# Pacing of the token scatter DMAs over two semaphores, and batched loading of the per-page expert numbers on the tensor engine

A Trainium2 kernel in raw Bass, reviewed for correctness before it was run.

## The reference

~~~python
import numpy as np
import jax
import jax.numpy as jnp
def _softmax(x, axis=-1):
    return jax.nn.softmax(x, axis=axis)
def _gelu(x):
    return jax.nn.gelu(x, approximate=True)
def _silu(x):
    return jax.nn.silu(x)
def _sigmoid(x):
    return jax.nn.sigmoid(x)
def _layernorm(x, axis=-1, eps=1e-05):
    m = jnp.mean(x, axis=axis, keepdims=True)
    v = jnp.var(x, axis=axis, keepdims=True)
    return (x - m) / jnp.sqrt(v + eps)
def _scatter_add(tgt, idx, src, axis=0):
    return tgt.at[idx].add(src)
def _segment_sum(src, seg, n):
    return jax.ops.segment_sum(src, seg, n)
kernel_name = 'mk_sandwich_d1_jaxref_r8_a65bbf'
def setup_inputs(seed: int=0):
    np.random.seed(seed)
    _w = jnp.asarray
    def _L0_attn_setup():
        import math
        import jax, jax.numpy as jnp
        import numpy as np
        D_MODEL = 256
        NUM_HEADS = 16
        D_HEAD = D_MODEL // NUM_HEADS
        THETA = 10000.0
        def _rope_tables(seq_len, d_head):
            idx = jnp.arange(0, d_head, 2, dtype=jnp.float32)
            inv_freq = THETA ** (-idx / d_head)
            angles = jnp.arange(seq_len, dtype=jnp.float32)[:, None] * inv_freq[None, :]
            return (jnp.cos(angles), jnp.sin(angles))
        def _apply_rope(x, cos, sin):
            B, H, S, d = x.shape
            xp = x.reshape(B, H, S, d // 2, 2)
            xe, xo = (xp[..., 0], xp[..., 1])
            rot = jnp.stack([xe * cos - xo * sin, xe * sin + xo * cos], axis=-1)
            return rot.reshape(B, H, S, d)
        key = jax.random.key(seed)
        k_x, k_q, k_k, k_v, k_o = jax.random.split(key, 5)
        std = math.sqrt(2.0 / (D_MODEL + D_MODEL))
        x = jax.random.normal(k_x, (4, 256, D_MODEL), dtype=jnp.float32)
        Wq = jax.random.normal(k_q, (D_MODEL, D_MODEL), dtype=jnp.float32) * std
        Wk = jax.random.normal(k_k, (D_MODEL, D_MODEL), dtype=jnp.float32) * std
        Wv = jax.random.normal(k_v, (D_MODEL, D_MODEL), dtype=jnp.float32) * std
        Wo = jax.random.normal(k_o, (D_MODEL, D_MODEL), dtype=jnp.float32) * std
        return {'x': x, 'Wq': Wq, 'Wk': Wk, 'Wv': Wv, 'Wo': Wo}
    _L0_attn_in = _L0_attn_setup()
    def _L0_ffn_setup():
        import jax, jax.numpy as jnp
        import numpy as np
        B, S, H = (4, 128, 256)
        E, K, I, SI = (16, 4, 176, 704)
        def _silu_mul(gu, inter):
            return jax.nn.silu(gu[:, :inter]) * gu[:, inter:]
        key = jax.random.key(seed)
        ks = jax.random.split(key, 7)
        s = 0.02
        return {'hidden_states': jax.random.normal(ks[0], (B, S, H), jnp.float32), 'gate_w': jax.random.normal(ks[1], (E, H), jnp.float32) * s, 'expert_gate_up': jax.random.normal(ks[2], (E, 2 * I, H), jnp.float32) * s, 'expert_down': jax.random.normal(ks[3], (E, H, I), jnp.float32) * s, 'shared_gate_up': jax.random.normal(ks[4], (2 * SI, H), jnp.float32) * s, 'shared_down': jax.random.normal(ks[5], (H, SI), jnp.float32) * s, 'shared_gate_vec': jax.random.normal(ks[6], (1, H), jnp.float32) * s}
    _L0_ffn_in = _L0_ffn_setup()
    _d = {'L0_attn_x': _L0_attn_in['x'], 'L0_attn_Wq': _L0_attn_in['Wq'], 'L0_attn_Wk': _L0_attn_in['Wk'], 'L0_attn_Wv': _L0_attn_in['Wv'], 'L0_attn_Wo': _L0_attn_in['Wo'], 'L0_ffn_gate_w': _L0_ffn_in['gate_w'], 'L0_ffn_expert_gate_up': _L0_ffn_in['expert_gate_up'], 'L0_ffn_expert_down': _L0_ffn_in['expert_down'], 'L0_ffn_shared_gate_up': _L0_ffn_in['shared_gate_up'], 'L0_ffn_shared_down': _L0_ffn_in['shared_down'], 'L0_ffn_shared_gate_vec': _L0_ffn_in['shared_gate_vec']}
    _x0 = _d['L0_attn_x']
    _d['L0_attn_x'] = jax.random.normal(jax.random.fold_in(jax.random.key(seed), 1), (4, 512, 256), dtype=_x0.dtype)
    del _x0
    return _d
def reference(L0_attn_x, L0_attn_Wq, L0_attn_Wk, L0_attn_Wv, L0_attn_Wo, L0_ffn_gate_w, L0_ffn_expert_gate_up, L0_ffn_expert_down, L0_ffn_shared_gate_up, L0_ffn_shared_down, L0_ffn_shared_gate_vec):
    def _L0_attn_ref(x, Wq, Wk, Wv, Wo):
        import math
        import jax, jax.numpy as jnp
        import numpy as np
        D_MODEL = 256
        NUM_HEADS = 16
        D_HEAD = D_MODEL // NUM_HEADS
        THETA = 10000.0
        def _rope_tables(seq_len, d_head):
            idx = jnp.arange(0, d_head, 2, dtype=jnp.float32)
            inv_freq = THETA ** (-idx / d_head)
            angles = jnp.arange(seq_len, dtype=jnp.float32)[:, None] * inv_freq[None, :]
            return (jnp.cos(angles), jnp.sin(angles))
        def _apply_rope(x, cos, sin):
            B, H, S, d = x.shape
            xp = x.reshape(B, H, S, d // 2, 2)
            xe, xo = (xp[..., 0], xp[..., 1])
            rot = jnp.stack([xe * cos - xo * sin, xe * sin + xo * cos], axis=-1)
            return rot.reshape(B, H, S, d)
        B, S, D = x.shape
        H, dh = (NUM_HEADS, D_HEAD)
        def proj(W):
            y = jnp.einsum('bsi,oi->bso', x, W)
            return y.reshape(B, S, H, dh).transpose(0, 2, 1, 3)
        q, k, v = (proj(Wq), proj(Wk), proj(Wv))
        cos, sin = _rope_tables(S, dh)
        q = _apply_rope(q, cos, sin)
        k = _apply_rope(k, cos, sin)
        scores = jnp.einsum('bhqd,bhkd->bhqk', q.astype(jnp.float32), k.astype(jnp.float32)) / math.sqrt(dh)
        causal = jnp.tril(jnp.ones((S, S), dtype=bool))
        scores = jnp.where(causal, scores, jnp.finfo(jnp.float32).min)
        probs = jax.nn.softmax(scores, axis=-1).astype(v.dtype)
        attn = jnp.einsum('bhqk,bhkd->bhqd', probs, v)
        attn = attn.transpose(0, 2, 1, 3).reshape(B, S, D)
        return jnp.einsum('bsi,oi->bso', attn, Wo)
    def _L0_ffn_ref(hidden_states, gate_w, expert_gate_up, expert_down, shared_gate_up, shared_down, shared_gate_vec):
        import jax, jax.numpy as jnp
        import numpy as np
        B, S, H = (4, 128, 256)
        E, K, I, SI = (16, 4, 176, 704)
        def _silu_mul(gu, inter):
            return jax.nn.silu(gu[:, :inter]) * gu[:, inter:]
        orig_shape = hidden_states.shape
        x = hidden_states.reshape(-1, H)
        router_logits = x @ gate_w.T
        routing_probs = jax.nn.softmax(router_logits.astype(jnp.float32), axis=-1)
        topk_w, topk_idx = jax.lax.top_k(routing_probs, K)
        topk_w = topk_w / topk_w.sum(axis=-1, keepdims=True)
        topk_w = topk_w.astype(x.dtype)
        combine = (jax.nn.one_hot(topk_idx, E, dtype=x.dtype) * topk_w[..., None]).sum(1)
        shared = _silu_mul(x @ shared_gate_up.T, SI) @ shared_down.T
        shared = shared * jax.nn.sigmoid(x @ shared_gate_vec.T)
        def step(acc, ew):
            w_gu, w_d, cw = ew
            h = _silu_mul(x @ w_gu.T, I)
            return (acc + h @ w_d.T * cw[:, None], None)
        acc0 = jnp.zeros_like(x)
        sparse, _ = jax.lax.scan(step, acc0, (expert_gate_up, expert_down, combine.T))
        return (shared + sparse).reshape(orig_shape)
    x = L0_attn_x
    x = x + _layernorm(_L0_attn_ref(_layernorm(x, axis=-1), L0_attn_Wq, L0_attn_Wk, L0_attn_Wv, L0_attn_Wo), axis=-1)
    x = x + _layernorm(_L0_ffn_ref(_layernorm(x, axis=-1), L0_ffn_gate_w, L0_ffn_expert_gate_up, L0_ffn_expert_down, L0_ffn_shared_gate_up, L0_ffn_shared_down, L0_ffn_shared_gate_vec), axis=-1)
    return x
_drawn_inputs = setup_inputs
def setup_inputs(seed=0):
    import zlib
    import numpy as np
    out = dict(_drawn_inputs(seed))
    spreads = {}
    factors = {}
    for name, (base, spread) in spreads.items():
        noise = np.random.default_rng([zlib.crc32(name.encode()), seed]).standard_normal(out[name].shape)
        drawn = base * np.exp(spread * noise) if base else spread * noise
        out[name] = jnp.asarray(drawn.astype(out[name].dtype))
    for name, factor in factors.items():
        out[name] = (out[name] * factor).astype(out[name].dtype)
    return out
~~~

## The kernel before

This version passed the check below.

Parts that the change does not touch are left out, as marked.

~~~python
from contextlib import ExitStack
import concourse.bass as bass
from concourse import mybir
P = 128
B, S, D = 4, 512, 256
H, DH = 16, 16
TB = S // P
NT = B * TB
KT = D // P
E, K, I, SI = 16, 4, 176, 704
EPS = 1e-5
SLOTS = 6
SR = SLOTS * DH
MR = 3
QR = SR + MR
OCT = 8
QUAD = 4
GC = E + 1
GU = 2 * KT * P
SH = -(-SI // P)
LCOLS = KT * 2 * I + D
SCOLS = LCOLS + D
WCOLS = SCOLS + LCOLS
PAGES = (B * S * K - E) // P + E
ORDER_S = [0, B - 1, 1, 2]
XIN, YOUT, STORE_LAG = 4, 4, 8
NEG = -1e30
ALU = mybir.AluOpType
ACT = mybir.ActivationFunctionType
AX = mybir.AxisListType
F32 = mybir.dt.float32
F32R = mybir.dt.float32r
BF16 = mybir.dt.bfloat16
Q_HI, Q_MID, Q_LOW = slice(0, 3), slice(3, 6, 2), 4
K_HI, K_MID, K_LOW = slice(2, 5), slice(0, 6, 5), 1
SLOT_HI, SLOT_MID = 2, 5
MAXU = [(0, 0, 8, 4), (1, 0, 4, 2), (1, 4, 4, 2)] + [(i, h, 2, 1) for i in (2, 3) for h in range(0, OCT, 2)]
SCU = [(0, 0, 2), (0, 2, 2), (1, 0, 2), (1, 2, 2), (2, 0, 4), (3, 0, 4)]
SC_LAST = [1, 3, 4, 5]
A_USERS = {"max": "D", "mturn": "A", "score": "A", "norm": "D", "turn1": "AD"}
P_USERS = {"turn": "AD", "qk": "D", "v": "A", "stack": "A"}
M_USERS = {"wo": "A", "turn2": "AD", "logit": "A", "lturn": "D"}
P_KINDS = {"xn", "turn", "qk", "v", "rot", "high", "split", "stack"}
M_KINDS = {"wo", "stat", "add", "xn2", "turn2", "logit", "lturn"}
def users_of(item):
    if item[0] == "stack" and item[2] == 3:
        return "D"
    return A_USERS.get(item[0]) or M_USERS.get(item[0]) or P_USERS.get(item[0], "")
def apart(eng):
    eng.nop(nofuse=True)
ORDER = [
    ("xn", 0), ("max", 0, 0), ("max", 0, 1), ("max", 0, 2), ("max", 0, 3), ("max", 0, 4), ("max", 0, 5), ("xn", 1),
    ("max", 0, 6), ("max", 0, 7), ("turn", 0), ("max", 0, 8), ("max", 0, 9), ("qk", 0), ("max", 0, 10), ("turn", 1),
    ("msplit", 0), ("wo",), ("max", 1, 0), ("xn", 2), ("qk", 1), ("xn", 3), ("mturn", 0), ("rot", 0), ("max", 1, 1),
    ("high", 0), ("vmove",), ("rot", 1), ("max", 1, 2), ("v", 0), ("high", 1), ("max", 1, 3), ("split", 0),
    ("turn", 2), ("score", 0, 0), ("score", 0, 1), ("stat",), ("v", 1), ("score", 0, 2), ("turn", 3),
    ("score", 0, 3), ("qk", 2), ("max", 1, 4), ("pv", 0, 0), ("stack", 0, 0), ("max", 1, 5), ("stack", 0, 1),
    ("score", 0, 4), ("pv", 0, 1), ("split", 1), ("score", 0, 5), ("v", 2), ("score", 1, 0), ("score", 1, 1),
    ("add",), ("pv", 0, 2), ("stack", 0, 2), ("score", 1, 2), ("pv", 0, 3), ("score", 1, 3), ("copy", 0),
    ("pv", 1, 0), ("rot", 2), ("stack", 0, 3), ("stack", 1, 0), ("score", 1, 4), ("max", 1, 6), ("max", 1, 7),
    ("high", 2), ("stack", 1, 1), ("max", 1, 8), ("max", 1, 9), ("pv", 1, 1), ("max", 1, 10), ("msplit", 1),
    ("stack", 1, 2), ("xn2",), ("score", 1, 5), ("qk", 3), ("pv", 1, 2), ("rot", 3), ("mturn", 1), ("pv", 1, 3),
    ("norm", 0), ("copy", 1), ("turn2",), ("v", 3), ("split", 2), ("stack", 1, 3), ("high", 3), ("score", 2, 0),
    ("logit",), ("score", 2, 1), ("score", 2, 2), ("stack", 2, 0), ("score", 2, 3), ("pv", 2, 0), ("score", 2, 4),
    ("split", 3), ("stack", 2, 1), ("norm", 1), ("pv", 2, 1), ("score", 2, 5), ("score", 3, 0), ("score", 3, 1),
    ("pv", 2, 2), ("pv", 2, 3), ("score", 3, 2), ("score", 3, 3), ("stack", 2, 2), ("pv", 3, 0), ("score", 3, 4),
    ("score", 3, 5), ("stack", 2, 3), ("copy", 2), ("pv", 3, 1), ("turn1", 0), ("stack", 3, 0), ("pv", 3, 2),
    ("pv", 3, 3), ("norm", 2), ("copy", 3), ("stack", 3, 1), ("norm", 3), ("stack", 3, 2), ("stack", 3, 3),
    ("lturn",), ("turn1", 1),
]
AP_ORDER = [
    ("xn", 0), ("xn", 1), ("max", 0, 0), ("max", 0, 1), ("max", 0, 2), ("max", 0, 3), ("max", 0, 4), ("max", 0, 5),
# ... lines 73 to 89 left out
P_ORDER = [
# ... lines 91 to 97 left out
AM_ORDER = [
# ... lines 99 to 111 left out
class Segment:
    def __init__(self, items, start):
# ... lines 114 to 116 left out
        for item in items:
# ... lines 118 to 125 left out
            self.upto[item] = dict(n)
            self.order[ring].append(item)
        self.total = n
    def at(self, kind, item):
# ... lines 130 to 132 left out
FREE = {"a": 0, "aA": 1, "aD": 1, "p": 0, "pA": 0, "pD": 0}
A_RING, P_RING = 2, 2
def segments():
    start, out = FREE, []
    for items in [P_ORDER, AP_ORDER] + [ORDER] * (B - 2) + [AM_ORDER]:
        seg = Segment(items, start)
        assert seg.total["a"] % A_RING == 0 and seg.total["p"] % P_RING == 0
        start = seg.after()
        out.append(seg)
    return out
def attention_block(nc, t, x_in, wqkv_in, wo_in, gw_in, rope_in):
    with ExitStack() as ctx:
        def sb(name, shape, dt=F32):
            return ctx.enter_context(nc.sbuf_tensor(name, shape, dt))
        def sem(name):
            return ctx.enter_context(nc.semaphore(name))
        a_ps = ctx.enter_context(nc.psum_tensor("a_ps", [P, A_RING, 2, 512], F32))
        a16 = a_ps[:].rearrange("p r b n -> p r (b n)").bitcast(BF16)
        p_ps = ctx.enter_context(nc.psum_tensor("p_ps", [P, P_RING, 512], F32))
        p16 = p_ps[:].bitcast(BF16)
        att_ps = ctx.enter_context(nc.psum_tensor("att_ps", [P, 2, 512], F32))
# ... lines 154 to 162 left out
        QT = sb("QT", [P, 2, H, S], BF16)
        KTt = sb("KTt", [P, 2, H, S], BF16)
        V = sb("V", [P, TB, H, 2 * DH])
# ... lines 166 to 261 left out
        def _(sp):
# ... lines 263 to 271 left out
            sp.dma_start(t["xs"].rearrange("(n p) d -> p n d", p=P),
                         zeros[:].unsqueeze(1).to_broadcast([P, PAGES, D])).then_inc(t["xs_zeroed"], 16)
            def emit(seg, item, a, p, m):
                kind = item[0]
# ... lines 276 to 284 left out
        def _(pool):
# ... lines 286 to 308 left out
            def emit(seg, item, a, p, m):
                kind = item[0]
                if kind == "rot":
                    s = item[1]
                    pool.wait_ge(p_dve, seg.at("pD", ("qk", s)))
                    pool.tensor_tensor(rot[:, s % 2, :], rot[:, s % 2, :], rest[:, s % 2, :],
                                       ALU.add).then_inc(roped, 1)
                    if a is None and s == TB - 1:
                        scales(1)
                elif kind == "split":
# ... lines 319 to 321 left out
                    for h, low in ((0, Q_LOW), (H, K_LOW)):
                        pool.tensor_tensor(sk[:, h:h + H, low, :], r[:, h:h + H, :], sk[:, h:h + H, SLOT_MID, :],
                                           ALU.subtract).then_inc(low_ready, 1)
                elif kind == "vmove" and a == 0:
                    before = [it[0] for it in seg.items[:seg.items.index(item)]]
                    pool.wait_ge(roped, TB + before.count("rot"))
# ... lines 328 to 346 left out
        def _(act):
# ... lines 348 to 350 left out
            def emit(seg, item, a, p, m):
# ... lines 352 to 356 left out
                elif kind == "v":
                    wait_unit(act, seg, item)
                    if item[1] == 0 and a is not None:
                        act.wait_ge(v_moved, a + 1)
                    nc.scalar.copy(Vn[:, item[1]], heads(p_ps[:, unit(seg, item), 0:D])).then_inc(p_act, 1)
                elif kind == "high":
# ... lines 363 to 367 left out
                    for h, where in ((0, Q_HI), (H, K_HI)):
                        src = r[:, h:h + H, :].unsqueeze(2).to_broadcast([P, H, 3, DH])
                        nc.scalar.copy(sk[:, h:h + H, where, :], src).then_inc(high_ready, 1)
                    if a is None and s == TB - 1:
                        act.wait_ge(mix_in_sem, 32)
                        nc.scalar.copy(wo_hi[:], ws_wo).then_inc(w_hi, 1)
                        nc.scalar.copy(gw_hi[:], ws_gw).then_inc(w_hi, 1)
                elif kind == "stack" and "A" in users_of(item):
                    move_stack(act, nc.scalar.copy, p_act, seg, item, p)
                elif kind == "vmove":
# ... lines 378 to 422 left out
        def _(dve):
# ... lines 424 to 448 left out
            def emit(seg, item, a, p, m):
                kind = item[0]
                if kind == "xn":
# ... lines 452 to 454 left out
                    row = p * TB + s
                    if s == 0 and a is not None:
                        dve.wait_ge(root_ready, 2)
                    xr, mean, scale = x_all[:, row, :], mv[:, row, 0:1], rs[:, row:row + 1]
                    nc.vector.tensor_scalar(xn[:, s % 2, :], xr, mean, scale, ALU.subtract,
                                            ALU.mult).then_inc(xn_ready, 1)
                    if a is None and s == 1:
                        dve.wait_ge(w_hi, 1)
                        weights_low(wqkv_lo, ws_qkv, wqkv_hi)
# ... lines 464 to 485 left out
                elif kind == "split":
# ... lines 487 to 492 left out
                    for h, where in ((0, Q_MID), (H, K_MID)):
                        src = r[:, h:h + H, :].unsqueeze(2).to_broadcast([P, H, 2, DH])
                        nc.vector.tensor_copy(sk[:, h:h + H, where, :], src).then_inc(mid_ready, 1)
                    if a is None and s == 1:
                        statistics(1)
                    if a is None and s == 3:
                        dve.wait_ge(w_hi, 3)
                        weights_low(wo_lo, ws_wo, wo_hi)
                        weights_low(gw_lo, ws_gw, gw_hi)
                elif kind == "stack" and "D" in users_of(item):
                    move_stack(dve, nc.vector.tensor_copy, p_dve, seg, item, p)
                elif kind == "max":
# ... lines 505 to 580 left out
        def _(pe):
# ... lines 582 to 596 left out
            def emit(seg, item, a, p, m):
# ... lines 598 to 606 left out
                elif kind in ("qk", "v"):
                    s = item[1]
                    pe.wait_ge(p_act, seg.at("pA", ("turn", s)))
                    pe.wait_ge(p_dve, seg.at("pD", ("turn", s)))
                    if a is None and s == 0:
                        pe.wait_ge(w_lo, 1)
                    r = take(seg, item)
# ... lines 614 to 627 left out
                elif kind == "max":
                    g, u = item[1:]
                    if g == 0 and u == 0:
                        pe.wait_ge(p_act, seg.start["pA"])
                        pe.wait_ge(p_dve, seg.start["pD"])
# ... lines 633 to 637 left out
                    for n in range(nh):
                        h = g * OCT + h0 + n
                        o = (n % hb) * w
                        nc.tensor.matmul(a_ps[:, r, n // hb, o:o + w], QT[0:SR, a % 2, h, i * P:(i + 1) * P],
                                         KTt[0:SR, a % 2, h, 0:w], start=True, stop=False, skip_group_check=True)
                        ins = nc.tensor.matmul(a_ps[:, r, n // hb, o + w - P:o + w], ident16[:], causal[:],
                                               start=False, stop=True, skip_group_check=True)
                    ins.then_inc(a_ready, 1)
                elif kind == "mturn":
# ... lines 647 to 666 left out
                elif kind == "pv":
# ... lines 668 to 675 left out
                    for n in range(QUAD):
                        u = next(u for u, (jj, h0, nh) in enumerate(SCU) if jj == j and h0 <= n < h0 + nh)
                        o = (n - SCU[u][1]) * w
                        ins = nc.tensor.matmul(att_ps[32 * n:32 * n + 32, q % 2, j * P:S], V[:, j, q * QUAD + n, :],
# ... lines 680 to 731 left out
def products(nc, out, left, right, first, last):
    for i, (l, r) in enumerate(((0, 0), (0, 1), (1, 0))):
        ins = nc.tensor.matmul(out, left[l], right[r], start=first and i == 0, stop=last and i == 2)
    return ins
def ffn_block(nc, t, wsh_in, wex_in, cst_in, cst16_in, out):
    with ExitStack() as ctx:
        def sb(name, shape, dt=F32):
            return ctx.enter_context(nc.sbuf_tensor(name, shape, dt))
        def sem(name):
            return ctx.enter_context(nc.semaphore(name))
        def pb(name, shape):
            return ctx.enter_context(nc.psum_tensor(name, shape, F32))
# ... lines 744 to 762 left out
        ctx.enter_context(nc.sbuf_tensor("w_rest", [P, w_top - nc.sbuf_base], mybir.dt.uint8))
# ... lines 764 to 794 left out
        key = sb("key", [P, NT, E])
        idx = sb("idx", [P, NT, K], mybir.dt.uint32)
        wk = sb("wk", [P, NT, K])
        cnt = sb("cnt", [P, 2, E])
        cmp = sb("cmp", [P, E, E])
        pages = sb("pages", [P, 2, E])
        fresh = sb("fresh", [P, E])
        cum = sb("cum", [P, 2, E + E // 2])
        ends = sb("ends", [P, 2, E])
        delta = sb("delta", [P, 3, E])
        late = sb("late", [P, 3, TB, E])
        tbl = sb("tbl", [P, 4])
        tbl16 = sb("tbl16", [P, 1], BF16)
        tab = sb("tab", [1, P], mybir.dt.int32)
        stats = sb("ystats", [P, TB, 6])
        mv = sb("ymv", [P, TB, 2])
        rs = sb("yrs", [P, TB])
        shift = sb("yshift", [P, TB])
        power = sb("ypower", [P, TB])
        wo_ready = sem("wo_ready")
        mix_copied = sem("mix_copied")
        fm_step = sem("fm_step")
        fm_var = sem("fm_var")
        fm_eps = sem("fm_eps")
        fm_root = sem("fm_root")
        fm_normed = sem("fm_normed")
        x2_turned = sem("x2_turned")
        x2_hi = sem("x2_hi")
        x2_lo = sem("x2_lo")
        logT_ready = sem("logT_ready")
        logT_copied = sem("logT_copied")
        logit_turned = sem("logit_turned")
        logit_ready = sem("logit_ready")
        const_set = sem("mconst_set")
        cst_in_sem = sem("cst_in_sem")
        step_done = sem("mstep_done")
        centred = sem("centred")
        exp_ready = sem("exp_ready")
        mask_ready = sem("mask_ready")
        rank_ready = sem("rank_ready")
        rank_read = sem("rank_read")
        idx_ready = sem("idx_ready")
        tbl_ready = sem("tbl_ready")
        tab_turned = sem("tab_turned")
        tab_ready = sem("tab_ready")
        scattered = sem("scattered")
        stage_in = [sem(f"stage_in{i}") for i in range(2)]
        shi_done = sem("shi_done")
        slo_done = sem("slo_done")
        ehi_done = sem("ehi_done")
        elo_done = sem("elo_done")
        w_ready = sem("w_ready")
        gate_ready = sem("gate_ready")
        up_ready = sem("up_ready")
        silu_done = sem("silu_done")
        hid_done = sem("hid_done")
        hid_hi_done = sem("hid_hi_done")
        hid_lo_done = sem("hid_lo_done")
        down_done = sem("down_done")
        y_copied = sem("y_copied")
        ysh_stored = [sem(f"ysh_stored{i}") for i in range(2)]
        h_zeroed = sem("h_zeroed")
        xin_in = [sem(f"xin_in{i}") for i in range(XIN)]
        r_turned = sem("r_turned")
        r_xhi = sem("r_xhi")
        r_xlo = sem("r_xlo")
        r_gu = sem("r_gu")
        r_silu = sem("r_silu")
        r_h = sem("r_h")
        r_hturned = sem("r_hturned")
        r_hhi = sem("r_hhi")
        r_hlo = sem("r_hlo")
        r_down = sem("r_down")
        r_y = sem("r_y")
        y_stored = [sem(f"y_stored{i}") for i in range(YOUT)]
        total_in = sem("total_in")
        got_in = [sem(f"got_in{i}") for i in range(NT)]
        c_step = sem("c_step")
        y_var = sem("y_var")
        y_eps = sem("y_eps")
        y_root = sem("y_root")
        y_out = sem("y_out")
        out_stored = sem("out_stored")
        PARTS = (slice(0, (B - 1) * TB), last_rows)
        NSTEP = B * SH
        LATE_X = 4
        RANK0, RANK1, TABLE = 5, 12, 15
        NEXT_X = {LATE_X: 1, 9: 2, 14: 3}
        block = ctx.enter_context(nc.Block())
        @block.sync
        def _(sp):
            def load_stage(i, src, cols):
                sp.dma_start(stage[:, i % 2, 0:cols], src).then_inc(stage_in[i % 2], 16)
            load_stage(0, wsh_in[0], GU + D)
            load_stage(1, wsh_in[1], GU + D)
            sp.dma_start(cst[:], cst_in).then_inc(cst_in_sem, 16)
            sp.dma_start(cst16[:], cst16_in).then_inc(cst_in_sem, 16)
            for i in range(2, SH):
                sp.wait_ge(slo_done, i - 1)
                load_stage(i, wsh_in[i], GU + D)
            def expert(e):
                if e < 2:
                    sp.wait_ge(slo_done, SH - 1 + e)
                else:
                    sp.wait_ge(w_ready, e - 1)
                load_stage(SH + e, wex_in[e], SCOLS)
            def store_shared(i):
                sp.wait_ge(y_copied, i + 1)
                b = ORDER_S[i]
                sp.dma_start(ysh[:, b * TB:(b + 1) * TB, :], yst[:, i % 2]).then_inc(ysh_stored[i % 2], 16)
            expert(0)
            expert(1)
            for i in range(B - 1):
                store_shared(i)
            for e in range(2, early):
                expert(e)
            expert(early)
            expert(early + 1)
            store_shared(B - 1)
            sp.wait_ge(scattered, 16 * NT * K)
            sp.wait_ge(x2_turned, B)
            rest = list(range(early + 2, E))
            for p in range(PAGES):
                if p >= XIN:
                    sp.wait_ge(r_turned, p - XIN + 1)
                sp.dma_start(xin[:, p % XIN, :], xs[p * P:(p + 1) * P, :]).then_inc(xin_in[p % XIN], 16)
                if p >= XIN and rest and p % 3 == 1:
                    expert(rest.pop(0))
                q = p - STORE_LAG
                if q >= 0:
                    sp.wait_ge(r_y, q + 1)
                    sp.dma_start(ys[q * P:(q + 1) * P, :], yout[:, q % YOUT, :]).then_inc(y_stored[q % YOUT], 16)
            for q in range(PAGES - STORE_LAG, PAGES):
                sp.wait_ge(r_y, q + 1)
                sp.dma_start(ys[q * P:(q + 1) * P, :], yout[:, q % YOUT, :]).then_inc(y_stored[q % YOUT], 16)
            for i in range(2):
                sp.wait_ge(ysh_stored[i], 16 * (B // 2))
            sp.wait_ge(r_down, PAGES)
            sp.dma_start(total[:], ysh).then_inc(total_in, 16)
            for b in range(B):
                sp.wait_ge(y_out, b + 1)
                sp.dma_start(out[:, b * TB:(b + 1) * TB, :], total[:, b * TB:(b + 1) * TB, :]).then_inc(out_stored, 16)
            sp.wait_ge(out_stored, 16 * B)
        @block.gpsimd
        def _(pool):
            pool.memset(count[:], 0.0).then_inc(const_set, 1)
            pool.memset(cum[:], 0.0).then_inc(const_set, 1)
            pool.memset(power[:], -0.5).then_inc(const_set, 1)
            pool.memset(h[:], 0.0).then_inc(h_zeroed, 1)
            pool.wait_ge(const_set, 3)
            def shared_low(i):
                pool.wait_ge(shi_done, i + 1)
                pool.tensor_tensor(sw_lo[:, i, :], stage[:, i % 2, 0:GU + D], sw_hi[:, i, :].bitcast(F32),
                                   ALU.subtract).then_inc(slo_done, 1)
            def root(n, var_sem, var, eps_sem, root_sem, to):
                pool.wait_ge(var_sem, n + 1)
                pool.tensor_scalar(to[:], var, EPS, None, ALU.add).then_inc(eps_sem, 1)
                pool.wait_ge(eps_sem, n + 1)
                pool.tensor_tensor(to[:], to[:], power[:], ALU.pow).then_inc(root_sem, 1)
            shared_low(0)
            root(0, fm_var, mmv[:, :, 1], fm_eps, fm_root, mrs)
            shared_low(1)
            root(1, fm_var, mmv[:, :, 1], fm_eps, fm_root, mrs)
            for i in range(2, SH):
                shared_low(i)
            pool.wait_ge(t["xs_zeroed"], 16)
            for part in range(2):
                pool.wait_ge(idx_ready, part + 1)
                if part:
                    pool.wait_ge(fm_normed, 1)
                for i in range(PARTS[part].start, PARTS[part].stop):
                    for k in range(K):
                        pool.indirect_dma_start(
                            out=xs[:, :], out_offset=bass.IndirectOffsetOnAxis(ap=idx[:, i, k:k + 1], axis=0),
                            in_=xrow[:, i, :], in_offset=None, bounds_check=PAGES * P - 1,
                            oob_is_err=False).then_inc(scattered, 16)
            pool.wait_ge(down_done, NSTEP)
            pool.wait_ge(scattered, 16 * NT * K)
            pool.wait_ge(w_ready, early)
            for e in range(early, E):
                if e > early:
                    pool.wait_ge(w_ready, e)
                n = SH + e
                s = E - 1 - e
                pool.wait_ge(stage_in[n % 2], 16 * (n // 2 + 1))
                pool.tensor_copy(w_all[:, s, 0:SCOLS], stage[:, n % 2, :]).then_inc(ehi_done, 1)
                pool.wait_ge(ehi_done, e + 1)
                pool.tensor_tensor(w_all[:, s, SCOLS:WCOLS], stage[:, n % 2, 0:LCOLS],
                                   w_all[:, s, 0:LCOLS].bitcast(F32), ALU.subtract).then_inc(elo_done, 1)
                pool.wait_ge(elo_done, e + 1 - early)
                pool.tensor_tensor(w_all[64:P, s, LCOLS:SCOLS], stage[64:P, n % 2, LCOLS:SCOLS],
                                   w_all[64:P, s, LCOLS:SCOLS].bitcast(F32), ALU.subtract).then_inc(w_ready, 1)
            for i in range(YOUT):
                pool.wait_ge(y_stored[i], 16 * len(range(i, PAGES, YOUT)))
            def gather(b):
                for i in range(b * TB, (b + 1) * TB):
                    for k in range(K):
                        pool.indirect_dma_start(
                            out=got[:, i, k, :], out_offset=None, in_=ys[:, :],
                            in_offset=bass.IndirectOffsetOnAxis(ap=idx[:, i, k:k + 1], axis=0),
                            bounds_check=PAGES * P - 1, oob_is_err=False).then_inc(got_in[i], 16)
            gather(0)
            for b in range(1, B):
                gather(b)
                root(b - 1, y_var, mv[:, :, 1], y_eps, y_root, rs)
            root(B - 1, y_var, mv[:, :, 1], y_eps, y_root, rs)
        @block.scalar
        def _(act):
            def exponentials(part):
                o = PARTS[part]
                act.wait_ge(centred, part + 1)
                nc.scalar.activation(eprob[:, o, E:GC], logit[:, o, E:GC], ACT.Exp, scale=-1.0).then_inc(exp_ready, 1)
                nc.scalar.activation(eprob[:, o, 0:E], eprob[:, o, 0:E], ACT.Exp).then_inc(exp_ready, 1)
            def shared_high(i):
                act.wait_ge(stage_in[i % 2], 16 * (i // 2 + 1))
                nc.scalar.copy(sw_hi[:, i, :], stage[:, i % 2, 0:GU + D]).then_inc(shi_done, 1)
            def expert_high(e):
                n = SH + e
                act.wait_ge(stage_in[n % 2], 16 * (n // 2 + 1))
                nc.scalar.copy(w_all[:, E - 1 - e, 0:SCOLS], stage[:, n % 2, :]).then_inc(ehi_done, 1)
            def x2_high(i):
                act.wait_ge(x2_turned, i + 1)
                if i >= 2:
# ... lines 1018 to 1029 left out
            for n in range(NSTEP):
# ... lines 1031 to 1049 left out
                if n >= NSTEP - early:
                    expert_high(n - (NSTEP - early))
            for p in range(-2, PAGES + 2):
                if 0 <= p < PAGES:
                    act.wait_ge(r_gu, p + 1)
                    if p >= 2:
                        act.wait_ge(r_h, p - 1)
                    nc.scalar.activation(rsilu[:, p % 2, :], gate_ps[:, p % 2, 0:I], ACT.Silu).then_inc(r_silu, 1)
                q = p + 2
                if q < PAGES:
                    act.wait_ge(r_turned, q + 1)
                    if q >= 2:
# ... lines 1062 to 1064 left out
                q = p - 1
                if 0 <= q < PAGES:
                    act.wait_ge(r_hturned, q + 1)
                    if q >= 2:
# ... lines 1069 to 1071 left out
                q = p - 2
                if 0 <= q < PAGES:
                    act.wait_ge(r_down, q + 1)
                    if q >= YOUT:
# ... lines 1076 to 1078 left out
        def _(dve):
# ... lines 1080 to 1200 left out
            def table():
# ... lines 1202 to 1206 left out
                link(nc.vector.scalar_tensor_tensor(out=tbl[:, 1:2], in0=before[:, 0, E - 1:E], scalar=-float(E),
                                                    in1=tbl[:, 0:1], op0=ALU.mult, op1=ALU.add))
                link(nc.vector.tensor_scalar(tbl[:, 2:3], tbl[:, 1:2], float(E - 1), None, ALU.min))
                nc.vector.tensor_scalar(tbl16[:], tbl[:, 2:3], 1.0, None, ALU.add).then_inc(tbl_ready, 1)
                yield
                dve.wait_ge(tab_turned, 1)
                nc.vector.tensor_copy(tab[:], m_ps[0:1, 0, 0:P]).then_inc(tab_ready, 1)
                yield
            def after_attention():
# ... lines 1216 to 1278 left out
            for n in range(NSTEP):
# ... lines 1280 to 1293 left out
                if n >= NSTEP - early:
                    expert_low(n - (NSTEP - early))
            for p in range(-2, PAGES + 1):
                if 0 <= p < PAGES:
                    dve.wait_ge(r_silu, p + 1)
                    if p >= 2:
# ... lines 1300 to 1305 left out
                q = p + 2
                if q < PAGES:
                    dve.wait_ge(r_xhi, q + 1)
                    nc.vector.tensor_tensor(xT_lo[:, q % 2], m_ps[:, q % 2, 0:D].rearrange("p (k n) -> p k n", k=KT),
                                            xT_hi[:, q % 2].bitcast(F32), ALU.subtract).then_inc(r_xlo, 1)
                q = p - 1
                if 0 <= q < PAGES:
                    dve.wait_ge(r_hhi, q + 1)
                    nc.vector.tensor_tensor(hT_lo[:, q % 2], up_ps[:, q % 2, 0:D].rearrange("p (k n) -> p k n", k=2),
# ... lines 1315 to 1354 left out
        def _(pe):
# ... lines 1356 to 1381 left out
            def ranks(part):
# ... lines 1383 to 1387 left out
                nc.tensor.matmul(to[:, 0:n * E], cst16[:, 0, :], mask16[:, o, :].rearrange("p n e -> p (n e)"),
                                 start=True, stop=False, skip_group_check=True)
                for i in range(n):
                    ins = nc.tensor.matmul(to[:, (i + 1) * E:(n + 1) * E].rearrange("p (n e) -> p n e", e=E),
                                           cst16[:, 1, :],
                                           mask16[:, o.start + i, :].unsqueeze(1).to_broadcast([P, n - i, E]),
                                           start=False, stop=i == n - 1, skip_group_check=True)
                ins.then_inc(rank_ready, 1)
            gate_up(0)
            for n in range(NSTEP):
# ... lines 1398 to 1413 left out
                        ins = products(nc, m_ps[:, 0, :], (t["gw_hi"][:, c, :], t["gw_lo"][:, c, :]),
                                       (x2T_hi[:, 1, c, :], x2T_lo[:, 1, c, :]), c == 0, c == KT - 1)
                    ins.then_inc(logT_ready, 1)
                if n == RANK0:
                    pe.wait_ge(logT_copied, 1)
                    for s in range(TB):
                        ins = nc.tensor.transpose(m_ps[:, 1, s * P:(s + 1) * P], logT[:, s * P:(s + 1) * P], ident[:])
                    ins.then_inc(logit_turned, 1)
                    ranks(0)
                if n == RANK1:
                    pe.wait_ge(logit_ready, 1)
                    pe.wait_ge(x2_lo, 3)
                    ranks(1)
                if n == TABLE:
                    pe.wait_ge(tbl_ready, 1)
                    pe.wait_ge(x2_lo, 4)
                    nc.tensor.matmul(m_ps[0:1, 0, 0:P], tbl16[:], ident16[:], start=True, stop=True).then_inc(tab_turned, 1)
                pe.wait_ge(hid_lo_done, n + 1)
                if j == 0:
                    if i == 0:
                        pe.wait_ge(mix_copied, 1)
                    else:
                        pe.wait_ge(y_copied, i)
                for s in range(TB):
                    cols = slice(s * P, (s + 1) * P)
                    for m, (l, r) in enumerate(((hid_hi, sw_hi), (hid_hi, sw_lo), (hid_lo, sw_hi))):
                        ins = nc.tensor.matmul(y_ps[:, s, :], l[:, n % 2, cols], r[:, j, GU:GU + D],
                                               start=(j == 0 and m == 0 and s % 2 == 0), stop=(j == SH - 1 and m == 2),
                                               skip_group_check=True)
                ins.then_inc(down_done, 1)
            pe.wait_ge(tab_ready, 1)
            needed = []
            def turn_in(p):
                pe.wait_ge(xin_in[p % XIN], 16 * (p // XIN + 1))
                if p >= 2:
                    pe.wait_ge(r_xlo, p - 1)
                for k in range(KT):
                    ins = nc.tensor.transpose(m_ps[:, p % 2, k * P:(k + 1) * P], xin[:, p % XIN, k * P:(k + 1) * P],
                                              ident[:])
                ins.then_inc(r_turned, 1)
            def weights(p, a, n):
                return w_all[:, bass.ds(E - needed[p], 1), a:a + n].rearrange("p o n -> p (o n)")
            turn_in(0)
            turn_in(1)
            for p in range(PAGES + 2):
                if p % 8 == 0:
                    for q in range(p, min(p + 8, PAGES)):
                        needed.append(pe.value_load(tab[0:1, q:q + 1], min_val=1, max_val=E))
                if p < PAGES:
                    pe.wait_ge(r_xlo, p + 1)
                    if p >= 2:
                        pe.wait_ge(r_h, p - 1)
                    pe.wait_ge(w_ready, needed[p])
                    for k in range(KT):
                        for m, (l, part) in enumerate(((xT_hi, 0), (xT_hi, 1), (xT_lo, 0))):
                            ins = nc.tensor.matmul(gate_ps[:, p % 2, 0:2 * I], l[:, p % 2, k, :],
                                                   weights(p, part * SCOLS + k * 2 * I, 2 * I),
                                                   start=k == 0 and m == 0, stop=k == KT - 1 and m == 2)
                    ins.then_inc(r_gu, 1)
                if p + 2 < PAGES:
                    turn_in(p + 2)
                q = p - 1
                if 0 <= q < PAGES:
                    pe.wait_ge(r_h, q + 1)
                    if q >= 2:
                        pe.wait_ge(r_hlo, q - 1)
                    nc.tensor.transpose(up_ps[:, q % 2, 0:P], h[:, q % 2, 0:P], ident[:])
                    nc.tensor.transpose(up_ps[:, q % 2, P:2 * P], h[:, q % 2, P:2 * P], ident[:]).then_inc(r_hturned, 1)
                q = p - 2
                if 0 <= q < PAGES:
                    pe.wait_ge(r_hlo, q + 1)
                    if q >= 2:
                        pe.wait_ge(r_y, q - 1)
                    else:
                        pe.wait_ge(y_copied, B)
                    to = y_ps[:, q % 2 * 2, :]
                    for m, (l, k, a) in enumerate(((hT_hi, 0, 2 * KT * I), (hT_hi, 0, SCOLS + 2 * KT * I),
                                                   (hT_lo, 0, 2 * KT * I), (hT_hi, 1, LCOLS), (hT_lo, 1, LCOLS))):
                        ins = nc.tensor.matmul(to, l[:, q % 2, k, :], weights(q, a, D), start=m == 0, stop=m == 4)
                    ins.then_inc(r_down, 1)
def build(nc, x, wqkv, wo, gw, rope, wsh, wex, cst, cst16, out):
    with ExitStack() as ctx:
        def sb(name, shape, dt=F32):
            return ctx.enter_context(nc.sbuf_tensor(name, shape, dt))
        t = {"x": sb("x_all", [P, NT, D]), "ident": sb("ident", [P, P]), "ident16": sb("ident16", [P, P], BF16),
             "logit": sb("logit", [P, NT, GC]), "row_base": nc.sbuf_base, "xrow": sb("xrow", [P, NT, D]),
             "w_base": nc.sbuf_base}
        for name, cols in (("attT", S), ("wo", D), ("gw", P)):
            for part in ("_hi", "_lo"):
                t[name + part] = sb(name + part, [P, KT, cols], F32R)
        for name, shape in (("xs", (PAGES * P, D)), ("ys", (PAGES * P, D)), ("ysh", (P, NT, D))):
            t[name] = nc.dram_tensor(name + "_dram", shape, F32, kind="Internal").ap()
        t["xs_zeroed"] = ctx.enter_context(nc.semaphore("xs_zeroed"))
        attention_block(nc, t, x, wqkv, wo, gw, rope)
        ffn_block(nc, t, wsh, wex, cst, cst16, out)
def kernel(L0_attn_x, L0_attn_Wq, L0_attn_Wk, L0_attn_Wv, L0_attn_Wo, L0_ffn_gate_w, L0_ffn_expert_gate_up,
# ... lines 1510 to 1532 left out
    for part in range(2):
        rows = np.concatenate([sg[part], fill])
        wsh.append(rows.reshape(SH, P, KT, P).transpose(0, 3, 2, 1).reshape(SH, P, KT * P))
    wsh.append(np.concatenate([np.asarray(L0_ffn_shared_down).T, fill]).reshape(SH, P, D))
    wsh = np.ascontiguousarray(np.concatenate(wsh, axis=2))
    gate_up = np.asarray(L0_ffn_expert_gate_up).transpose(0, 2, 1)
# ... lines 1539 to 1549 left out
    cst16 = np.ascontiguousarray(cst16).astype(np.dtype("bfloat16"))
    nc = bacc.Bacc("TRN2", target_bir_lowering=False, num_devices=1)
    arrays, args = {}, {}
    for name, a in (("x", x), ("wqkv", wqkv), ("wo", wo), ("gw", gw), ("rope", rope), ("wsh", wsh), ("wex", wex),
                    ("cst", cst), ("cst16", cst16)):
        arrays[f"in_{name}_dram"] = a
        args[name] = nc.dram_tensor(f"in_{name}_dram", a.shape, mybir.dt.from_np(a.dtype), kind="ExternalInput").ap()
    out = nc.dram_tensor("out_dram", (P, NT, D), F32, kind="ExternalOutput").ap()
# ... lines 1558 to 1562 left out
~~~

## The change

The change limits how many indirect scatters into `xs` are in flight. The 64 scatters alternate between `PACE` = 2 semaphores, and each one waits for the scatter two places before it, so at most two are outstanding. The readers of `xs` and the reuse of the row storage wait on both semaphores. The tensor engine also fetches its expert numbers from `tab` in groups of up to eight with one multi-value load call, in place of a separate `value_load` per page.

~~~diff
--- before.py
+++ after.py
@@ -23,8 +23,9 @@
 WCOLS = SCOLS + LCOLS
 PAGES = (B * S * K - E) // P + E
 ORDER_S = [0, B - 1, 1, 2]
 XIN, YOUT, STORE_LAG = 4, 4, 8
+PACE = 2
 NEG = -1e30
 ALU = mybir.AluOpType
 ACT = mybir.ActivationFunctionType
 AX = mybir.AxisListType
@@ -836,9 +837,9 @@
         idx_ready = sem("idx_ready")
         tbl_ready = sem("tbl_ready")
         tab_turned = sem("tab_turned")
         tab_ready = sem("tab_ready")
-        scattered = sem("scattered")
+        scattered = [sem(f"scattered{i}") for i in range(PACE)]
         stage_in = [sem(f"stage_in{i}") for i in range(2)]
         shi_done = sem("shi_done")
         slo_done = sem("slo_done")
         ehi_done = sem("ehi_done")
@@ -910,9 +911,10 @@
                 expert(e)
             expert(early)
             expert(early + 1)
             store_shared(B - 1)
-            sp.wait_ge(scattered, 16 * NT * K)
+            for i in range(PACE):
+                sp.wait_ge(scattered[i], 16 * (NT * K // PACE))
             sp.wait_ge(x2_turned, B)
             rest = list(range(early + 2, E))
             for p in range(PAGES):
                 if p >= XIN:
@@ -963,14 +965,18 @@
                 if part:
                     pool.wait_ge(fm_normed, 1)
                 for i in range(PARTS[part].start, PARTS[part].stop):
                     for k in range(K):
+                        n = i * K + k
+                        if n >= PACE:
+                            pool.wait_ge(scattered[n % PACE], 16 * (n // PACE))
                         pool.indirect_dma_start(
                             out=xs[:, :], out_offset=bass.IndirectOffsetOnAxis(ap=idx[:, i, k:k + 1], axis=0),
                             in_=xrow[:, i, :], in_offset=None, bounds_check=PAGES * P - 1,
-                            oob_is_err=False).then_inc(scattered, 16)
+                            oob_is_err=False).then_inc(scattered[n % PACE], 16)
             pool.wait_ge(down_done, NSTEP)
-            pool.wait_ge(scattered, 16 * NT * K)
+            for i in range(PACE):
+                pool.wait_ge(scattered[i], 16 * (NT * K // PACE))
             pool.wait_ge(w_ready, early)
             for e in range(early, E):
                 if e > early:
                     pool.wait_ge(w_ready, e)
@@ -1455,11 +1461,11 @@
                 return w_all[:, bass.ds(E - needed[p], 1), a:a + n].rearrange("p o n -> p (o n)")
             turn_in(0)
             turn_in(1)
             for p in range(PAGES + 2):
-                if p % 8 == 0:
-                    for q in range(p, min(p + 8, PAGES)):
-                        needed.append(pe.value_load(tab[0:1, q:q + 1], min_val=1, max_val=E))
+                if p % 8 == 0 and p < PAGES:
+                    needed.extend(nc.values_load_multi_w_load_instructions(
+                        tab[0:1, p:min(p + 8, PAGES)], engines=[mybir.EngineType.PE], min_val=1, max_val=E)[1])
                 if p < PAGES:
                     pe.wait_ge(r_xlo, p + 1)
                     if p >= 2:
                         pe.wait_ge(r_h, p - 1)
~~~

## The check

The check is the build for the chip, then a run in the instruction-level simulator with its race detector on. The run must end, and the outputs must be finite and agree with the reference within bounds. The ways it can end:

A. it passes
B. a data race: two accesses to the same memory (SBUF, PSUM or DRAM) that nothing orders, a PSUM bank conflict among them
C. a semaphore race: a wait that different increments can meet, or an increment or clear that is not ordered with a wait and can change what the wait sees
D. deadlock or hang: instructions wait on each other for ever, whether the build finds the cycle, the simulator stops, or the run times out
E. NaN or inf turns up in an output or on the way
F. wrong values: finite, but they differ from the reference by more than the check allows
G. a read of memory that was never written or still holds another tile's data, or an access out of bounds
H. the build refuses the kernel: no space, an operand or instruction that the hardware rules do not allow, or a check of the builder such as low-precision accumulation
I. the chip stops the program with an error

## The review, before the run

**Scatter counts.** `NT * K` is 16 * 4 = 64. `n = i * K + k` runs from 0 to 63 without a gap, provided `last_rows` is rows 12 to 15: part 0 is `slice(0, (B - 1) * TB)`, rows 0 to 11, which gives n 0 to 47. Even n increments `scattered[0]` and odd n increments `scattered[1]`, 32 times each, so each ends at 512. Both final waits ask for `16 * (NT * K // PACE)` = 512. The division is exact, so no scatter escapes the final waits.

**Pace wait.** Before scatter n, exactly n // 2 earlier scatters were issued on its semaphore, and the wait is for `16 * (n // PACE)`. At n = 2 it asks for 16 and only scatter 0 has incremented. At n = 63 it asks for 496 after 31 scatters. Each wait therefore needs the full total issued so far, and no later DMA can supply a missing increment. The Trainium skill's "DMA: Bandwidth & Descriptors" page advises one semaphore per in-flight slot, which is this form.

**Deadlock.** The pool engine now stalls inside the loop, but only on DMAs it has already issued. Those need `xs_zeroed`, `idx_ready` and `fm_normed`, all waited for before issue as they were earlier. All `shared_low` and both `fm` `root` calls precede the scatters, so `slo_done` and `fm_root` do not depend on the new waits. The sync engine's expert loads before its scatter wait depend on `slo_done` or on `w_ready` up to `early`. The pool engine's own `w_ready` increments come after the scatters in both versions.

**Ordering of `xs` and the row storage.** The sync engine still waits for all 64 scatters before its first `xin` load, now through two waits. The pool engine waits on both semaphores before it converts the late experts into `w_all`. No old edge is lost and the new waits only add order. Two neighbouring scatters may overlap in time, but earlier all 64 could.

**Python scope.** The new `n` in the pool body does not disturb `root(n, ...)`, which has its own parameter. The expert loop sets `n = SH + e` again before use. Loop variable `i` is rebound wherever it is used next. A leftover use of `scattered` as a single semaphore in the omitted lines would break the build, but every visible use is converted. One extra semaphore takes the visible FFN list to about ninety.

**Batched load.** `PAGES` = 8176 // 128 + 16 = 63 + 16 = 79. The groups start at p = 0, 8, ..., 72; the last slice is `tab[0:1, 72:79]` with seven values, so `needed` gets 79 entries. The loop runs to p = 80, where the old range was empty; the new `p < PAGES` guard avoids an empty slice. `needed[p]` exists before `pe.wait_ge(w_ready, needed[p])`, and `weights(q, ...)` with q = p - 2 uses an older entry.

`pe.wait_ge(tab_ready, 1)` precedes every load, and no visible code rewrites `tab`. The table is clamped with `ALU.min` to 15 and then 1 is added, so the upper bound of 16 holds. `E - needed[p]` stays in 0 to 15. Live values number about ten, the eight of a group plus two from the previous one, as before.

**Least trusted place.** `values_load_multi_w_load_instructions(...)[1]` deserves the least trust. The code relies on the second element being one value per column, on eight destination registers being accepted by one call, and on the values working both in `wait_ge` and in `bass.ds`. The name and the index agree with a pair of load instructions and values, and `engines` names only the tensor engine. A mistake here would most likely surface as a build refusal.

**Numerics and layout.** No arithmetic, shape or dtype changes. The gathers, `got_in` and the output path are untouched.

Chances: A 0.77, B 0.03, C 0.03, D 0.03, E 0.01, F 0.03, G 0.02, H 0.07, I 0.01.

Forecast: A

## The result

The version passed the check. It also gave the right result on a Trainium2 chip.

## An earlier try

An earlier version of this change failed with a semaphore race:

~~~text
SemaphoreRace: Pool (I-4909) waits for semaphore $169 scattered >= 16, which can be met by Pool (I-4903) (incremented it to 16) and also by Pool (I-4906) (incremented it to 32): on hardware the wait may pass after either.
~~~

From that version to this one:

~~~diff
--- before.py
+++ after.py
@@ -832,19 +832,19 @@
         centred = sem("centred")
         exp_ready = sem("exp_ready")
         mask_ready = sem("mask_ready")
         rank_ready = sem("rank_ready")
         rank_read = sem("rank_read")
         idx_ready = sem("idx_ready")
         tbl_ready = sem("tbl_ready")
         tab_turned = sem("tab_turned")
         tab_ready = sem("tab_ready")
-        scattered = sem("scattered")
+        scattered = [sem(f"scattered{i}") for i in range(PACE)]
         stage_in = [sem(f"stage_in{i}") for i in range(2)]
         shi_done = sem("shi_done")
         slo_done = sem("slo_done")
         ehi_done = sem("ehi_done")
         elo_done = sem("elo_done")
         w_ready = sem("w_ready")
         gate_ready = sem("gate_ready")
         up_ready = sem("up_ready")
         silu_done = sem("silu_done")
@@ -906,19 +906,20 @@
             expert(0)
             expert(1)
             for i in range(B - 1):
                 store_shared(i)
             for e in range(2, early):
                 expert(e)
             expert(early)
             expert(early + 1)
             store_shared(B - 1)
-            sp.wait_ge(scattered, 16 * NT * K)
+            for i in range(PACE):
+                sp.wait_ge(scattered[i], 16 * (NT * K // PACE))
             sp.wait_ge(x2_turned, B)
             rest = list(range(early + 2, E))
             for p in range(PAGES):
                 if p >= XIN:
                     sp.wait_ge(r_turned, p - XIN + 1)
                 sp.dma_start(xin[:, p % XIN, :], xs[p * P:(p + 1) * P, :]).then_inc(xin_in[p % XIN], 16)
                 if p >= XIN and rest and p % 3 == 1:
                     expert(rest.pop(0))
                 q = p - STORE_LAG
@@ -959,26 +960,28 @@
             for i in range(2, SH):
                 shared_low(i)
             pool.wait_ge(t["xs_zeroed"], 16)
             for part in range(2):
                 pool.wait_ge(idx_ready, part + 1)
                 if part:
                     pool.wait_ge(fm_normed, 1)
                 for i in range(PARTS[part].start, PARTS[part].stop):
                     for k in range(K):
-                        if i * K + k >= PACE:
-                            pool.wait_ge(scattered, 16 * (i * K + k + 1 - PACE))
+                        n = i * K + k
+                        if n >= PACE:
+                            pool.wait_ge(scattered[n % PACE], 16 * (n // PACE))
                         pool.indirect_dma_start(
                             out=xs[:, :], out_offset=bass.IndirectOffsetOnAxis(ap=idx[:, i, k:k + 1], axis=0),
                             in_=xrow[:, i, :], in_offset=None, bounds_check=PAGES * P - 1,
-                            oob_is_err=False).then_inc(scattered, 16)
+                            oob_is_err=False).then_inc(scattered[n % PACE], 16)
             pool.wait_ge(down_done, NSTEP)
-            pool.wait_ge(scattered, 16 * NT * K)
+            for i in range(PACE):
+                pool.wait_ge(scattered[i], 16 * (NT * K // PACE))
             pool.wait_ge(w_ready, early)
             for e in range(early, E):
                 if e > early:
                     pool.wait_ge(w_ready, e)
                 n = SH + e
                 s = E - 1 - e
                 pool.wait_ge(stage_in[n % 2], 16 * (n // 2 + 1))
                 pool.tensor_copy(w_all[:, s, 0:SCOLS], stage[:, n % 2, :]).then_inc(ehi_done, 1)
                 pool.wait_ge(ehi_done, e + 1)
@@ -1455,20 +1458,19 @@
                                               ident[:])
                 ins.then_inc(r_turned, 1)
             def weights(p, a, n):
                 return w_all[:, bass.ds(E - needed[p], 1), a:a + n].rearrange("p o n -> p (o n)")
             turn_in(0)
             turn_in(1)
             for p in range(PAGES + 2):
                 if p % 8 == 0 and p < PAGES:
                     needed.extend(nc.values_load_multi_w_load_instructions(
-                        tab[0:1, p:min(p + 8, PAGES)], engines=[mybir.EngineType.PE], min_val=1, max_val=E,
-                        skip_runtime_bounds_check_because="VectorE has bounded the table to 1..E")[1])
+                        tab[0:1, p:min(p + 8, PAGES)], engines=[mybir.EngineType.PE], min_val=1, max_val=E)[1])
                 if p < PAGES:
                     pe.wait_ge(r_xlo, p + 1)
                     if p >= 2:
                         pe.wait_ge(r_h, p - 1)
                     pe.wait_ge(w_ready, needed[p])
                     for k in range(KT):
                         for m, (l, part) in enumerate(((xT_hi, 0), (xT_hi, 1), (xT_lo, 0))):
                             ins = nc.tensor.matmul(gate_ps[:, p % 2, 0:2 * I], l[:, p % 2, k, :],
                                                    weights(p, part * SCOLS + k * 2 * I, 2 * I),
~~~

## Why

**The pace wait is the riskiest place, and the earlier try shows why.** That try kept one semaphore and waited with `pool.wait_ge(scattered, 16 * (i * K + k + 1 - PACE))`. The value 16 arises only at `i * K + k` = 2, because 16 * (2 + 1 - 2) = 16. At that point scatters 0 and 1 have both been issued and nothing has waited for either. Each adds 16 to the same semaphore.

The wait does not show that scatter 0 has finished, since scatter 1 alone could fill it. The tool reported exactly this: the wait for 16 "can be met by Pool (I-4903) (incremented it to 16) and also by Pool (I-4906) (incremented it to 32)". The Trainium skill, "DMA: Bandwidth & Descriptors", describes the same hazard on the chip. A DMA's engines finish independently, so a later DMA's early increments can fill the count of an earlier one, and the page advises one semaphore per in-flight slot.

**Two semaphores remove the ambiguity.** The passing version waits with `pool.wait_ge(scattered[n % PACE], 16 * (n // PACE))` and increments `scattered[n % PACE]`.

- Before scatter n is issued, exactly n // 2 scatters have been issued on its semaphore, so the wait asks for their full total. At n = 2 it asks for 16 and only scatter 0 has been issued there. At n = 63 it asks for 496 after the 31 scatters 1, 3, ..., 61.
- Scatter n - 2 was itself issued only after the wait that covers scatter n - 4. So one scatter at most is in flight per semaphore, and the completion of one scatter alone can meet each pace wait.

**The final waits cover all 64 scatters.** The count is `NT * K` = 16 * 4 = 64, or 32 per semaphore, so each ends at 512. Both the sync engine and the pool engine wait for `16 * (NT * K // PACE)` = 512 on each. The sync wait stands before the first `xin` load from `xs`, and the pool wait before the late experts are converted into `w_all`.

A `PACE` that does not divide 64 would break this. With `PACE` = 3, `scattered[0]` would receive 22 increments while the final wait asked for 16 * 21, so scatter 63 could still be writing `xs` when the page loads began. That is worked from the code and was not run.

**The new stalls close no cycle.** In the pool program all `shared_low` calls and both first-stage `root` calls come before the scatter loop. `xs_zeroed`, `idx_ready` and `fm_normed` are waited for in the same order as before. The added waits depend only on DMAs that the pool engine has already issued.

**The batched load keeps its alignment.** `PAGES` = 8176 // 128 + 16 = 79. The groups start at 0, 8, ..., 72, and the last slice, `tab[0:1, 72:79]`, gives seven values, so `needed` ends with 79 entries. The outer loop runs to p = 80. That is past the last page, and 80 is a multiple of 8. The guard `and p < PAGES` keeps an empty slice, `tab[0:1, 80:79]`, from reaching the call. In the old code the inner range was simply empty there. What the call does with an empty slice was not run.

`pe.wait_ge(tab_ready, 1)` precedes every load. The table is bounded above by `ALU.min` with `float(E - 1)`, then one is added, so `E - needed[p]` cannot go below 0.

**What the evidence does not settle.** The step to the passing version also dropped the `skip_runtime_bounds_check_because` argument. The report of the earlier try names only `scattered`, so nothing shows whether that argument mattered. No run separates the batched load from the pacing. The lower bound of the table, and the uniqueness of the scattered rows, rest on lines not printed. The passes on the simulator and the chip are the evidence for them.

## On a chip

On the chip each scatter's sixteen increments land engine by engine and, on a shared semaphore, may mix with those of a neighbouring DMA; this rests on the skill page "DMA: Bandwidth & Descriptors". Here the code lets each pace wait be filled by one in-flight scatter only, and the chip run gave the right result, though one result does not cover every timing.

## The review in hindsight

The forecast was right. The deciding step was the pace wait: "Each wait therefore needs the full total issued so far, and no later DMA can supply a missing increment." That is the property the earlier try lacked, and the review checked it with numbers at n = 2 and n = 63.

The review also checked that the division by `PACE` is exact and that the guard avoids an empty slice at p = 80. It put its least trust in the multi-value load call, at 0.07 for a build refusal, and the build accepted it. That was a fair place for doubt, since the call's body is not in the code.

One smaller point was left implicit in the review's remark on one semaphore per in-flight slot. Besides the full-total argument, the chain of waits keeps a single scatter in flight per semaphore. Saying so would have made the contrast with a shared counter plain.

## What to carry to other kernels

When a change limits how many DMAs are in flight, check every intermediate wait on the engine that issues them: where it is to show that an outstanding DMA has finished, its threshold must equal the full total issued on that semaphore before the wait. A counter shared by two outstanding DMAs fails this when the wait asks for only one of them, because either one can meet the lower threshold. With one semaphore per in-flight slot, check that a slot's earlier DMA is waited for before its next one is issued. Then check that the final waits add up to every DMA, which with a floor division needs the count to divide exactly.
